# A change to a kernel

A Trainium2 kernel in raw Bass for eight cores. Each change is traced through the code before it is run; then its result is given, and at the end why.

## The inputs

The reference program's inputs, by name, type and shape, before any split over the cores:

~~~text
L0_attn_u: float32 [8, 512, 128]
L0_attn_W_in: float32 [772, 128]
L0_attn_conv_w: float32 [512, 1, 4]
L0_attn_conv_b: float32 [512]
L0_attn_W_rxbc: float32 [512, 256]
L0_attn_W_rdt: float32 [4, 256]
L0_attn_dt_bias: float32 [4]
L0_attn_A_log: float32 [4]
L0_attn_D_param: float32 [4]
L0_attn_norm_w: float32 [256]
L0_attn_W_out: float32 [128, 256]
L0_ffn_centroids: float32 [8, 128]
L0_ffn_ln_g: float32 [8, 128]
L0_ffn_ln_b: float32 [8, 128]
L0_ffn_w1: float32 [8, 512, 128]
L0_ffn_b1: float32 [8, 512]
L0_ffn_w2: float32 [8, 128, 512]
L0_ffn_b2: float32 [8, 128]
L1_attn_Wq: float32 [128, 128]
L1_attn_Wk: float32 [128, 128]
L1_attn_Wv: float32 [128, 128]
L1_ffn_cn_w1: float32 [128, 128]
L1_ffn_cn_b1: float32 [128]
L1_ffn_cn_w2: float32 [128, 64]
L1_ffn_cn_b2: float32 [64]
L1_ffn_cn_w3: float32 [64, 32]
L1_ffn_cn_b3: float32 [32]
L1_ffn_cn_w4: float32 [32, 1]
L1_ffn_cn_b4: float32 [1]
L1_ffn_gc_w1: float32 [128, 64]
L1_ffn_gc_b1: float32 [64]
L1_ffn_gc_w2: float32 [64, 32]
L1_ffn_gc_b2: float32 [32]
L1_ffn_gc_w3: float32 [32, 1]
L1_ffn_gc_b3: float32 [1]
L1_ffn_adaptive_range: float32 [1]
L2_attn_W_kqv: float32 [384, 128]
L2_ffn_gate_w: float32 [16, 128]
L2_ffn_w_gate: float32 [16, 128, 64]
L2_ffn_w_up: float32 [16, 128, 64]
L2_ffn_w_down: float32 [16, 64, 128]
L2_ffn_sw_gate: float32 [128, 64]
L2_ffn_sw_up: float32 [128, 64]
L2_ffn_sw_down: float32 [64, 128]
L3_attn_q_w: float32 [128, 128]
L3_attn_q_b: float32 [128]
L3_attn_k_w: float32 [128, 128]
L3_attn_k_b: float32 [128]
L3_attn_v_w: float32 [128, 128]
L3_attn_v_b: float32 [128]
L3_attn_out_w: float32 [128, 128]
L3_attn_out_b: float32 [128]
L3_attn_rel_embed: float32 [40, 16]
L3_attn_gru_const: float32 [1, 16, 1, 1]
L3_attn_gru_w: float32 [8, 8]
L3_attn_gru_b: float32 [8]
L3_ffn_W_exp: float32 [128, 512]
L3_ffn_b_exp: float32 [512]
L3_ffn_up_weights: float32 [9, 256, 2, 2]
L3_ffn_up_bias: float32 [512]
L3_ffn_down_weights: float32 [9, 256, 2, 2]
L3_ffn_W_con: float32 [512, 128]
L3_ffn_b_con: float32 [128]
L3_ffn_down_bias: float32 [128]
~~~

## The kernel

This version passes the check below. Parts that the changes do not touch are left out, as marked.

~~~python
from contextlib import ExitStack, contextmanager
import numpy as np
import concourse.bass as bass
from concourse import mybir
F32 = mybir.dt.float32
ACT = mybir.ActivationFunctionType
ALU = mybir.AluOpType
AX = mybir.AxisListType
P = 128
CORES = 8
NT = 512
TOK = NT
CK = TOK // P
CH = P
NCHK = TOK // CH
CHUNKS = [slice(k * CH, (k + 1) * CH) for k in range(NCHK)]
LN_EPS = 1e-5
@contextmanager
def stage(nc, *names):
    with signals(nc, *names) as own:
        with nc.Block() as block:
            yield block, own
@contextmanager
def signals(nc, *names):
    with ExitStack() as ctx:
        own = {n: ctx.enter_context(nc.semaphore(n)) for n in names}
        yield own
        numbers = sorted(s.num for s in own.values())
        first = 0
        for i in range(len(numbers)):
            if i + 1 == len(numbers) or numbers[i + 1] != numbers[i] + 1:
                nc.gpsimd.sem_clear(range(numbers[first], numbers[i] + 1))
                first = i + 1
        nc.all_engine_barrier()
def layernorm_stage(nc, mem, src, dst, meanwhile=None, issue=None, loaded=None):
    xc, sq, rs, ps = mem["ln_xc"], mem["ln_sq"], mem["ln_rs"], mem["ps"]
    ones = mem["ones_mean"]
    with stage(nc, "mean_ready", "centred", "squared", "var_ready", "ln_done", "rstd_ready") as (block, s):
        if meanwhile is not None:
            @block.gpsimd
            def _(pool):
                meanwhile(pool)
        if issue is not None:
            @block.sync
            def _(sp):
                issue(sp)
        @block.tensor
        def _(pe):
            if loaded is not None:
                loaded(pe)
            for k in range(NCHK):
                pe.matmul(ps[k][:, 0:CH], ones[:, :], src[:, CHUNKS[k]], start=True, stop=True).then_inc(s["mean_ready"], 1)
            for k in range(NCHK):
                pe.wait_ge(s["squared"], k + 1)
                pe.matmul(ps[NCHK + k][:, 0:CH], ones[:, :], sq[:, k, :], start=True, stop=True).then_inc(s["var_ready"], 1)
        @block.scalar
        def _(act):
            for k in range(NCHK):
                act.wait_ge(s["centred"], k + 1)
                act.activation(sq[:, k, :], xc[:, k, :], ACT.Square).then_inc(s["squared"], 1)
            for k in range(NCHK):
                act.wait_ge(s["var_ready"], k + 1)
                act.activation(rs[:, k, :], ps[NCHK + k][:, 0:CH], ACT.Ln, bias=mem["eps"][:, 0:1]).then_inc(s["ln_done"], 1)
                act.wait_ge(s["ln_done"], k + 1)
                act.activation(rs[:, k, :], rs[:, k, :], ACT.Exp, scale=-0.5).then_inc(s["rstd_ready"], 1)
        @block.vector
        def _(dve):
            for k in range(NCHK):
                dve.wait_ge(s["mean_ready"], k + 1)
                dve.tensor_tensor(xc[:, k, :], src[:, CHUNKS[k]], ps[k][:, 0:CH], ALU.subtract).then_inc(s["centred"], 1)
            for k in range(NCHK):
                dve.wait_ge(s["centred"], k + 1)
                dve.wait_ge(s["rstd_ready"], k + 1)
                dve.tensor_tensor(dst[:, CHUNKS[k]], xc[:, k, :], rs[:, k, :], ALU.mult)
NE = 8
FT = 4
NHM = 4
HF = 64
DI = NHM * HF
C_T, B_T, X_T = 0, 1, (2, 3)
PRE = (B_T, C_T, X_T[0], X_T[1])
HN = CK * NHM
BT_COLS = (CK - 1) * P
START_SWEEPS = 2
# ... lines 85 to 91 stand in the diff
def layer0(nc, mem, A, x1, f, pb, bias_dram, prepared, later):
    with ExitStack() as ctx:
        def sb(name, shape, dt=F32):
            return ctx.enter_context(nc.sbuf_tensor("l0_" + name, shape, dt))
        x0, xn = sb("x0", [P, TOK]), sb("xn", [P, TOK])
        gff = sb("gff", [P, TOK])
        w_out = sb("w_out", [P, 2, P])
        m = dict(
            w_r=sb("w_r", [P, W_PARTS, 2, 4 * P], BF16), w_rdt=sb("w_rdt", [P, 2, W_PARTS, NHM], BF16), Yb=sb("Yb", [P, 2, 1 + TOK], BF16), dtb=sb("dtb", [P, CK * NHM]), a_neg=sb("a_neg", [P, CK * NHM]),
            d_diag=sb("d_diag", [P, 2, P]), upto=sb("upto", [P, P]), after=sb("after", [P, P]),
            zs=sb("zs", [P, 2, TOK]), pin=sb("pin", [P, 4, TOK]), dt_raw=sb("dt_raw", [P, CK * NHM]), Y=sb("Y", [P, 2, TOK]),
            act=sb("act", [P, 4, TOK]), bT=sb("bT", [P, CK - 1, P]), Gm=sb("Gm", [P, CK, P]), decay=sb("decay", [P, CK, NHM, P]),
            GM=sb("GM", [P, CK, NHM, P]), lda_upto=sb("lda_upto", [P, CK, NHM, P]), dtx=sb("dtx", [P, CK, DI]), dtxe=sb("dtxe", [P, CK - 1, DI]),
            S=sb("S", [P, CK - 1, DI]), E=sb("E", [P, 2, TOK]), t1=sb("t1", [P, 2, TOK]), g=sb("g", [P, 2, TOK]), rs=sb("rs", [P, TOK]),
            small=sb("small", [P, 2 * CK * NHM]), **{k: sb(k, [P, CK * NHM]) for k in ("dtr", "dt_w", "dt_abs", "dt", "lda", "dt_end")})
        m["ident"], m["ones"] = mem["ident"], mem["ones"]
        start = dict(m, low=True, **{k: sb("start_" + k, list(m[k].shape), BF16) for k in START_WEIGHTS}, **{k: halved(m[k]) for k in START_BUFFERS})
        flag, worst = sb("flag", [1, 1], mybir.dt.int32), sb("worst", [P, 1])
        mix = mixture_memory(sb, pb[:, :, :].rearrange("p h c -> p (h c)"), mem, A, xn, gff)
        mix["coef_dram"] = nc.dram_tensor("moe_coef", (NE, TOK), F32, kind="Internal").ap()
        with signals(nc, *ROUTED) as routed:
            with ExitStack() as setup, signals(nc, "x_loaded", "prepare_loaded", "mixer_loaded") as own:
                def own_sb(name, shape, dt=F32):
                    return setup.enter_context(nc.sbuf_tensor("l0_" + name, shape, dt))
                w_in = m["dtx"][:, :, :].rearrange("p a b -> p (a b)")[:, 0:6 * P].rearrange("p (k e) -> p k e", k=6)
                w_dt = own_sb("w_dt", [P, NHM])
                raw = [m[n][:, :, :, :].rearrange("p c h t -> p (c h t)")[:, k * (3 + TOK):(k + 1) * (3 + TOK)] for n, k in
                       (("decay", 0), ("decay", 1), ("decay", 2), ("lda_upto", 0))]
                conv_w, conv_b, vec = own_sb("conv_w", [P, 4, 4]), own_sb("conv_b", [P, 4]), own_sb("vec", [P, 4])
                w_raw = mix["cbc"][:, 0:2, :]
                wdt_raw = own_sb("wdt_raw", [P, 2, NHM])
                loads = [(w_in[:, :, :], A["w_in"]), (w_dt[:, :], A["w_dt"]), (w_raw, A["w_r"]), (wdt_raw[:, :, :], A["w_rdt"]),
                         (w_out[:, :, :], A["w_out"]), (conv_w[:, :, :], A["conv_w"]), (conv_b[:, :], A["conv_b"]), (vec[:, :], A["vec"]),
                         (m["dtb"][:, :], A["dt_bias"]), (m["a_neg"][:, :], A["A_log"]), (m["upto"][:, :], A["upto"]), (m["after"][:, :], A["after"])]
                prepare = prepare_memory(lambda name, shape: setup.enter_context(nc.sbuf_tensor("l3_" + name, shape, F32)), m, A)
                def first_loads(sp):
                    sp.dma_start(x0[:, :], A["x0"]).then_inc(own["x_loaded"], 16)
                    for dst, src in prepare["loads"]:
                        sp.dma_start(dst, src).then_inc(own["prepare_loaded"], 16)
                layernorm_stage(nc, mem, x0, xn, None, first_loads, lambda pe: pe.wait_ge(own["x_loaded"], 16))
                prepare_stage(nc, mem, own["prepare_loaded"], f, prepare, bias_dram, prepared,
                              [(dst, src, prepared["moe_loaded"]) for dst, src in mix["loads"][:MIX_FIRST]]
                              + [(dst, src, own["mixer_loaded"]) for dst, src in loads]
                              + [(dst, src, prepared["experts_loaded"]) for dst, src in mix["loads"][MIX_FIRST:]])
                mixer_setup(nc, mem, own, 16 * len(loads), m, start, mix, prepared["moe_loaded"], routed, w_in, w_dt, raw, conv_w, conv_b, vec, w_out,
                            w_raw, wdt_raw, later)
            out = dict(worst=worst, flag=flag, w_out=w_out, x0=x0, x1=x1, gate=gff, scaled=mix["tmp"][0])
            recurrence(nc, mem, [start] * START_SWEEPS + [m] * SWEEPS, out, mix, prepared["experts_loaded"], routed)
        settled = nc.values_load(flag[0:1, 0:1], min_val=0, max_val=1)
        with nc.If(settled < 1):
            with nc.Fori(0, MORE_SWEEPS):
# ... lines 143 to 149 stand in the diff
                @block.vector
                def _(dve):
                    dve.tensor_copy(worst[:, :], worst[:, :])
        nc.end_all_ifs()
def halved(t):
    dims = [f"d{n}" for n in range(len(t.shape) - 1)]
    flat = t[tuple(slice(None) for _ in t.shape)].rearrange(f"p {' '.join(dims)} -> p ({' '.join(dims)})")
    half = flat[:, 0:int(np.prod(t.shape[1:])) // 2].bitcast(mybir.dt.bfloat16)
    return half.rearrange(f"p ({' '.join(dims)}) -> p {' '.join(dims)}", **dict(zip(dims[:-1], t.shape[1:-1])))
def starting_weights(pool, m, start):
    for k in START_WEIGHTS[1:]:
        whole = tuple(slice(None) for _ in m[k].shape)
        pool.tensor_copy(start[k][whole], m[k][whole])
ROUTED = ("pick_done", "pick_stored", "pick_spread", "ct_done", "stored", "spread", "t_ready")
def mixer_setup(nc, mem, own, all_loaded, m, start, w, first_loaded, routed, w_in, w_dt, raw, conv_w, conv_b, vec, w_out, w_raw, wdt_raw, later):
    ps = mem["ps"]
    pin, zs, xn = m["pin"], m["zs"], w["xn"]
    aff, affx, ea, key, rank, coef = (w[n] for n in ("aff", "affx", "ea", "key", "rank", "coef"))
    first = 16 * MIX_FIRST
    with stage(nc, "raw_zero", "expd", "scaled", "diag", "projected", "dt_mm", "moved", "newest", "conv", "ln_mm", "ln_c", "ln_sq", "ln_ln", "ln_rs", "xh_done",
               "aff_mm", "a1", "ea_done", "a2", "mx", "eq", "k2", "oh", "coef_done", "pick_mm", "ct_mm", "wdt") as (block, s):
        @block.sync
        def _(sp):
            pick_dram = nc.dram_tensor("moe_pick", (NE, TOK), F32, kind="Internal").ap()
            sp.wait_ge(routed["pick_done"], 1)
            sp.dma_start(pick_dram, w["pickT"][:, :]).then_inc(routed["pick_stored"], 16)
            sp.wait_ge(routed["ct_done"], 1)
            sp.dma_start(w["coef_dram"], w["coefT"][:, :]).then_inc(routed["stored"], 16)
            sp.wait_ge(routed["pick_stored"], 16)
            sp.dma_start(w["xe"][:, :, :], pick_dram.partition_broadcast(P)).then_inc(routed["pick_spread"], 16)
            for dst, src, done in later:
                sp.dma_start(dst, src).then_inc(done, 16)
        @block.gpsimd
        def _(pool):
            for r in raw:
                pool.memset(r[:, 0:3], 0.0).then_inc(s["raw_zero"], 1)
            pool.memset(m["Yb"][:, :, 0:1], 0.0)
            pool.memset(m["E"][:, :, 0:P], 0.0)
            pool.wait_ge(s["ln_c"], 1)
            pool.wait_ge(s["ln_rs"], 1)
            pool.tensor_tensor(w["xh"], w["xh"], w["rstd"], ALU.mult).then_inc(s["xh_done"], 1)
            pool.wait_ge(own["mixer_loaded"], all_loaded)
            pool.tensor_tensor(wdt_raw[:, :, :], wdt_raw[:, :, :], vec[:, 2:4][:, :, None].to_broadcast([P, 2, NHM]), ALU.mult).then_inc(s["wdt"], 1)
            for part in range(W_PARTS):
                pool.wait_ge(s["wdt"], 2 * part + 1)
                pool.tensor_copy(m["w_rdt"][:, :, part, :], wdt_raw[:, :, :]).then_inc(s["wdt"], 1)
                if part < W_PARTS - 1:
                    pool.wait_ge(s["wdt"], 2 * part + 2)
                    pool.tensor_tensor(wdt_raw[:, :, :], wdt_raw[:, :, :], m["w_rdt"][:, :, part, :], ALU.subtract).then_inc(s["wdt"], 1)
            pool.wait_ge(s["diag"], 2)
            starting_weights(pool, m, start)
        @block.tensor
        def _(pe):
            pe.wait_ge(first_loaded, first)
            pe.matmul(ps[6][:, :], mem["ones_mean"][:, :], xn[:, :], start=True, stop=True).then_inc(s["ln_mm"], 1)
            for t in range(CK):
                last = pe.matmul(ps[7][:, t * NE:(t + 1) * NE], xn[:, t * P:(t + 1) * P], w["cent"][:, :], start=True, stop=True)
            last.then_inc(s["aff_mm"], 1)
            pe.wait_ge(own["mixer_loaded"], all_loaded)
            for k in range(4):
                pe.matmul(ps[k][:, :], w_in[:, k, :], xn[:, :], start=True, stop=True).then_inc(s["projected"], 1)
            pe.wait_ge(s["ln_sq"], 1)
            pe.matmul(ps[6][:, :], mem["ones_mean"][:, :], w["sq"], start=True, stop=True).then_inc(s["ln_mm"], 1)
            pe.wait_ge(s["oh"], 1)
            for t in range(CK):
                last = pe.transpose(ps[7][0:NE, t * P:(t + 1) * P], key[:, t, :], mem["ident"][:, :])
            last.then_inc(s["pick_mm"], 1)
            for k in range(4, 6):
                pe.matmul(ps[k][:, :], w_in[:, k, :], xn[:, :], start=True, stop=True).then_inc(s["projected"], 1)
            pe.wait_ge(s["coef_done"], 1)
            pe.wait_ge(s["newest"], 1)
            for t in range(CK):
                last = pe.transpose(ps[0][0:NE, t * P:(t + 1) * P], coef[:, t, :], mem["ident"][:, :])
            last.then_inc(s["ct_mm"], 1)
            pe.wait_ge(s["newest"], 2)
            for c in range(CK):
                last = pe.matmul(ps[1][:, c * NHM:(c + 1) * NHM], xn[:, c * P:(c + 1) * P], w_dt[:, :], start=True, stop=True)
            last.then_inc(s["dt_mm"], 1)
        @block.scalar
        def _(act):
# ... lines 230 to 264 left out
        def _(dve):
# ... lines 266 to 294 left out
            for pair in ((0, 1), (2, 3)):
                for tap in range(3):
                    for k in pair:
# ... lines 298 to 303 left out
                        dve.scalar_tensor_tensor(pin[:, k, :], raw[k][:, tap:tap + TOK], conv_w[:, k, tap:tap + 1], pin[:, k, :],
# ... lines 305 to 310 left out
def mixture_memory(sb, lent, mem, A, xn, gff):
    w = dict(xn=xn, gff=gff)
    at = 0
    for name, shape in (("w1", (NE, FT * P)), ("w2", (NE, FT, P)), ("cbc", (NE, TOK)), ("h", (FT, TOK))):
# ... lines 315 to 318 left out
    w.update(
        xe=sb("xe", [P, NE, TOK]), xh=mem["ln_xc"][:, :, :].rearrange("p k t -> p (k t)"),
# ... lines 321 to 323 left out
        coef=sb("coef", [P, CK, NE]), coefT=sb("coefT", [NE, TOK]), pickT=sb("pickT", [NE, TOK]))
# ... lines 325 to 348 left out
def recurrence(nc, mem, sweeps, out, w=None, loaded=None, routed=None):
# ... lines 350 to 370 left out
    with stage(nc, *PER_SWEEP, *(MIXED if w else ()), *(ENDING if out else ())) as (block, s):
# ... lines 372 to 380 left out
        def _(pe):
# ... lines 382 to 404 left out
            def sweep(k, m):
# ... lines 406 to 413 left out
                def feed_back(h):
                    if k:
                        need(pe, "fed_back", k - 1, h + 1)
                    for n, p in enumerate(PRE):
                        for part in range(parts):
                            last = pe.matmul(ps[n][:, :], w_r[:, part, h, p * P:(p + 1) * P], Yb[:, h, 0:TOK],
# ... lines 420 to 638 left out
        def _(dve):
# ... lines 640 to 757 left out
            if True:
# ... lines 759 to 770 left out
                dve.tensor_reduce(rs[0:1, 0:1], ps[1][0:1, 0:P], AX.X, ALU.max).then_inc(s["worst_done"], 1)
                dve.wait_ge(s["worst_done"], 2)
                dve.tensor_scalar(rs[0:1, 0:1], rs[0:1, 0:1], SETTLED, None, ALU.is_le).then_inc(s["worst_done"], 1)
# ... lines 774 to 823 left out
def layer1(nc, mem, x, W, stacks, all_loaded, bias_loads):
    with ExitStack() as ctx:
        def sb(name, shape, dt=F32):
            return ctx.enter_context(nc.sbuf_tensor("l1_" + name, shape, dt))
        xn = sb("xn", [P, TOK])
# ... lines 829 to 1301 left out
def layer2(nc, mem, x, W, stacks):
    ps = mem["ps"]
    NE, TOPK, NPAIR = 16, 8, 8
    with ExitStack() as ctx:
        def sb(name, shape, dt=F32):
            return ctx.enter_context(nc.sbuf_tensor("l2_" + name, shape, dt))
        xn, sat = sb("xn", [P, TOK]), sb("sat", [P, TOK])
# ... lines 1309 to 1311 left out
        NTILE = TOK // P
        sq = sb("sq", [P, TOK])
# ... lines 1314 to 1319 left out
        cT = sb("cT", [NE, TOK])
        share = sb("share", [P, NPAIR, TOK])
        with ExitStack() as attn, signals(nc, "sent", "c_stored", "c_spread", *STACKS_LOADED) as signal:
# ... lines 1323 to 1397 left out
            share_dram = nc.dram_tensor("l2_share_dram", (NPAIR, 2, TOK), F32, kind="Internal").ap()
# ... lines 1399 to 1406 left out
        sl, us = sb("sl", [P, 3, TOK]), sb("us", [P, 2, TOK])
# ... lines 1408 to 1579 left out
def layer3(nc, mem, x, W, stacks, f, pb, prepared):
    ps = mem["ps"]
    with ExitStack() as ctx:
        def sb(name, shape, dt=F32):
            return ctx.enter_context(nc.sbuf_tensor("l3_" + name, shape, dt))
        xn, sat = sb("xn", [P, TOK]), sb("sat", [P, TOK])
# ... lines 1586 to 1648 left out
        with ExitStack() as ffn:
# ... lines 1650 to 1652 left out
            FCH = TOK // NF
# ... lines 1654 to 1752 left out
def program(nc, A, out, layers=4):
    with ExitStack() as ctx:
        x1 = ctx.enter_context(nc.sbuf_tensor("x1", [P, TOK], F32))
# ... lines 1756 to 1788 left out
def kernel(**inputs):
# ... lines 1790 to 1794 left out
    out = nc.dram_tensor("out_x", (P, TOK), F32, kind="ExternalOutput").ap()
# ... lines 1796 to 1798 left out
~~~

## The check

Each version is built for the chip and then run in the instruction-level simulator with its race detector on. The run must end, and the outputs must be finite and agree with the reference within bounds. A version can fail by a data race, a semaphore race, a deadlock, NaN or inf, wrong values, a read of memory that it has not written, or a refusal by the build. The simulator fills memory that was never written with NaN and refuses most reads of bytes that still belong to an earlier tile.

## Change 1, to the kernel above

~~~diff
--- before.py
+++ after.py
@@ -85,7 +85,7 @@
 SWEEPS = 5
 MORE_SWEEPS = 3
 W_PARTS = 3
-SETTLED = 2.0 ** -13
+SETTLED = 2.0 ** -40
 START_BUFFERS = ("act", "bT", "GM", "lda_upto", "dtx", "dtxe", "S", "t1")
 START_WEIGHTS = ("lda", "d_diag", "upto", "after", "ident", "ones")
 BF16 = mybir.dt.bfloat16
@@ -143,7 +143,7 @@
                 recurrence(nc, mem, [m], out)
             settled = nc.values_load(flag[0:1, 0:1], min_val=0, max_val=1)
             with nc.If(settled < 1):
-                with nc.Fori(0, TOK - SWEEPS - MORE_SWEEPS):
+                with nc.Fori(0, 20):
                     recurrence(nc, mem, [m], out)
             nc.end_all_ifs()
             with stage(nc, "checked") as (block, s):
~~~

### Trace

1. Hunk one alters the constant `SETTLED` from 2^-13 to 2^-40. It is used in `dve.tensor_scalar(rs[0:1, 0:1], rs[0:1, 0:1], SETTLED, None, ALU.is_le)`, which touches `rs[0:1, 0:1]` and, through it, the flag. Hunk two alters the trip count of the inner `nc.Fori` from `TOK - SWEEPS - MORE_SWEEPS` = 512 - 5 - 3 = 504 to 20. No buffer, bank, semaphore or shape changes.

2. What does the constant do? `dve.tensor_reduce(rs[0:1, 0:1], ps[1][0:1, 0:P], AX.X, ALU.max)` takes the largest change over 128 values, a wait on `worst_done` at 2 follows, then `is_le` against the constant gives 1 or 0. The immediate is fp32; 2^-40 is a normal fp32 number, about 9.1e-13, so the operand is legal. The result is still 0 or 1, inside `min_val=0, max_val=1` of `values_load`.

3. When is the flag 1 now? The worst change between two sweeps must be at most 9.1e-13. Whether the measure is absolute or relative lies in lines left out. With fp32 values of order one, a rounding step is about 1.2e-7 (2^-23), so a nonzero change normally exceeds the limit. The flag is 1 mainly when two successive sweeps give identical stored values, a worst of exactly 0. Since feedback goes through `Yb` in BF16, a fixed point with identical bits is possible after enough sweeps.

4. Path of execution. First `[start] * START_SWEEPS + [m] * SWEEPS`: 2 low sweeps and 5 full ones. `settled < 1` is then likely true, so the `If` body runs `nc.Fori(0, MORE_SWEEPS)`, 3 trips. The flag is loaded again; if still 0, the inner loop runs 20 trips where 504 stood. In the passing version these bodies may never have run in the simulator; now they probably do.

5. Does a repeated `recurrence(nc, mem, [m], out)` hold together? It opens `with stage(nc, *PER_SWEEP, *(MIXED if w else ()), *(ENDING if out else ()))`, with `w=None`. `stage` opens `signals`, which on leaving clears each run of numbers with `nc.gpsimd.sem_clear` and then calls `nc.all_engine_barrier()`. So trip 2 of a loop begins with semaphores at 0. Is the clear ordered after the last waits? The block ends before the clear, and the barrier follows it; the same exit serves every stage of the kernel, including the first recurrence, which runs unconditionally. How the block joins its engines is not printed.

6. Does the single sweep read anything unwritten? With k = 0, `if k:` skips the wait on `fed_back`, and `pe.matmul(ps[n][:, :], w_r[:, part, h, ...], Yb[:, h, 0:TOK]` reads `Yb` left by the earlier sweeps. Column 0 was zeroed by `pool.memset(m["Yb"][:, :, 0:1], 0.0)`. `pin`, `zs` and the weights remain allocated, because the `If` stands inside the `ExitStack` of `layer0`, and `m` does not include the `setup` buffers. Could the recurrence with `w` have overwritten something the later sweeps need? `halved(m[k])` aliases start buffers onto `act`, `bT`, `GM`, which each full sweep recomputes by the names; `pin` is not in that list. `lent` from `pb` serves the mixture, not `m`.

7. `out` holds `scaled=mix["tmp"][0]` and `gate`, `x0`, `x1`: the ending would be formed again. If `x1` were built by adding onto itself, repetition would spoil it, and if the mixture's result were overwritten, likewise. Lines 759 to 823 are partly left out; the design takes `x0` and `x1` as separate buffers, which suggests a fresh write from `x0`. The unseen lines decide.

8. After the loops, `checked` runs, whose body shows `dve.tensor_copy(worst[:, :], worst[:, :])`. Its purpose is not visible in full: `worst` is [P, 1] and written by each ending. Lines 147 to 149 stand unchanged between the hunks and the vector block, the diff's last context line being the `checked` stage.

9. Accuracy: 7 sweeps already met 2^-13 or were carried on; 3 and 20 more can only bring the iteration nearer its fixed point. Causal feedback would in the worst case need 512 steps, yet ordinary inputs settle in a few. Time: at most 23 more sweeps, far less than 504.

10. The riskiest new access is the read of `Yb` and `pin` in conditional sweeps, closed by the allocations of `m` outliving the `If` and by the clear and barrier in `signals`. No fault follows from the printed lines; the forecast is a pass, with the seldom-run fallback as the residual risk.

Verdict before the run: it passes the check (chance of passing: 70 in 100).

### Result

The version failed with a data race.

~~~text
RaceCondition: Single-core race (core 0)
WRITE(l0_flag) without proper synchronization with prior op READ(l0_flag) which is SP_sequencer instruction #105, but this WRITE is only synchronized with SP_sequencer instructions through #103.
Prior Instruction I-3084 :  SP TensorLoad out=[R[SP_tmp_load_l0_flag_3079]] in=[dt.int32@l0_flag_set:[[1, 1], [1, 1]]] 
Current Instruction I-3414 : DVE TensorCopy wait:S[worst_done]>=3 out=[dt.int32@l0_flag_set:[[1, 1], [1, 1]]] in=[dt.float32@l0_rs_set:[[512, 1], [1, 1]]]  update:S[flag_done]++1
~~~

## Trying a fix

The message sets a DVE TensorCopy that writes `l0_flag` after waiting for `worst_done` at 3 against SP's TensorLoad of `l0_flag`, instruction #105. The DVE write is ordered with SP only through #103. The load comes from `nc.values_load(flag[0:1, 0:1], ...)`; the write is the ending of a later `recurrence(nc, mem, [m], out)`. The barrier in `signals` stands before the load, and nothing before the next ending makes DVE wait for SP's read. `SETTLED = 2.0 ** -40` set this off: the flag likely stays 0, so the `If` body rewrites it. A repair has to order every engine's load before the next sweep's write. The message does not say which of the two loads is meant, and both have the same gap, so each needs `nc.all_engine_barrier()` between load and branch. There every engine takes part whichever way the branch goes.

~~~diff
--- before.py
+++ after.py
@@ -139,8 +139,10 @@
             recurrence(nc, mem, [start] * START_SWEEPS + [m] * SWEEPS, out, mix, prepared["experts_loaded"], routed)
         settled = nc.values_load(flag[0:1, 0:1], min_val=0, max_val=1)
+        nc.all_engine_barrier()
         with nc.If(settled < 1):
             with nc.Fori(0, MORE_SWEEPS):
                 recurrence(nc, mem, [m], out)
             settled = nc.values_load(flag[0:1, 0:1], min_val=0, max_val=1)
+            nc.all_engine_barrier()
             with nc.If(settled < 1):
                 with nc.Fori(0, 20):
~~~

Each barrier comes after the load in SP's stream and before any DVE instruction of the next sweep, so the flag's write is ordered after the read. All engines reach both barriers the same number of times, and no buffer or named semaphore is added. The remaining risk is a second fault in the fallback sweeps, whose endings are mostly left out and which may never have run before. The patch itself looks sound, so a pass is more likely than not. Chance of passing: 76 in 100.

The patched version passed the check.

The run confirms that the race is gone and that no second fault shows in the simulator; the patched version was not run on a chip. The patch cures the fault and keeps both hunks of the change. It adds some order beyond the need: each barrier also runs where the `settled < 1` test right after it is false and no further sweep rewrites the flag. No run tested either barrier alone, so neither is proven necessary.

## Why change 1 failed

The rule, from the code and the message, is that a rewrite of the flag must be ordered after every engine's read. The passing kernel has the same lines: at 2^-13 its `If` body likely never ran, so no write followed the load.

A chip has the hazard: the Trainium skill's architecture overview says engines run in parallel and unsynced concurrent access to the same memory is a real hazard. A late SP could read the new flag and branch differently from the other engines (not run).

The trace in hindsight. Step 4 reached the key fact, that the conditional bodies "now they probably do" run, and step 2 had quoted `values_load`, but neither was treated as a read of SBUF by the engines. Step 5 then asked only whether semaphores are clean on trip 2, and took safety from "the same exit serves every stage of the kernel, including the first recurrence". The first recurrence has no flag load in front of it. Step 7 considered `x0`, `x1` and `scaled` when the ending is formed again and left out `flag`, which `out = dict(worst=worst, flag=flag, ...)` also carries.

The printed order was enough to raise the question: load, `nc.If(settled < 1)`, `nc.Fori(0, MORE_SWEEPS)`, `recurrence(nc, mem, [m], out)`, with no barrier printed between the load and the sweep. Step 10 therefore named the wrong riskiest access: `Yb` and `pin`, instead of the flag's rewrite. The counts 504, 3 and 20 are right.

To carry over. When a changed threshold makes a conditional body run, check whether that body rewrites the word the condition was loaded from, and whether something after the load, not only before it, orders every reading engine ahead of that write.
